# A change to a kernel

A Trainium2 kernel in Tile for eight cores. Each change is traced through the code before it is run; then its result is given, and at the end why.

## The inputs

From the reference program:

~~~python
kernel_name = 'mk_xattn_ffn_d1_seqx_r8_6848a2'
~~~

The reference program's inputs, by name, type and shape, before any split over the cores:

~~~text
x: bfloat16 [4, 256, 256]
ctx_1024: bfloat16 [4, 256, 128]
L0_xattn_in_proj_w: bfloat16 [256, 128]
L0_xattn_conv_w: bfloat16 [256, 4]
L0_xattn_conv_b: bfloat16 [256]
L0_xattn_x_proj_w: bfloat16 [40, 256]
L0_xattn_dt_proj_w: bfloat16 [256, 8]
L0_xattn_dt_proj_b: bfloat16 [256]
L0_xattn_A_log: bfloat16 [256, 16]
L0_xattn_D: bfloat16 [256]
L0_ffn_w_gate: bfloat16 [256, 8]
L0_ffn_w1: bfloat16 [8, 256, 512]
L0_ffn_w3: bfloat16 [8, 256, 512]
L0_ffn_w2: bfloat16 [8, 512, 256]
~~~

## The kernel

This version passes the check below.

~~~python
from contextlib import ExitStack
import concourse.bass as bass
import concourse.tile as tile
from concourse import mybir
from concourse.replica_groups import get_cc_xor_peer_info
F32 = mybir.dt.float32
BF16 = mybir.dt.bfloat16
ACT = mybir.ActivationFunctionType
ALU = mybir.AluOpType
GROUPS = [list(range(8))]
def input_shard_spec():
    ab = ("core_a", "core_b")
    return {
        "x": (ab, "hbm", None),
        "ctx_1024": (ab, None, None),
        "L0_xattn_dt_proj_w": ("hbm", None),
        "L0_xattn_dt_proj_b": ("hbm",),
        "L0_xattn_A_log": ("hbm", None),
        "L0_xattn_D": ("hbm",),
    }
BDVE = (0, 1)
WARM = (1, 0, 0, 0, 0, 0, 0, 0)
def kernel(tc: tile.TileContext, ins: dict, outs: list) -> None:
    nc = tc.nc
    eng = mybir.EngineType
    with (
        tc.sbuf_pool(name="const", bufs=1) as cp,
        tc.sbuf_pool(name="work", bufs=4) as wp,
        tc.manual_schedule(engines={eng.PE, eng.Activation, eng.DVE, eng.Pool, eng.SP}),
    ):
        with ExitStack() as ctx:
            _body(ctx, tc, nc, ins, outs[0], cp, wp)
def _body(ctx, tc, nc, ins, out, cp, wp):
    ctx_sb = cp.tile([128, 2, 128], BF16, name="ctx_sb")
    win_sb = cp.tile([128, 2, 128], BF16, name="win_sb")
    cw_sb = cp.tile([128, 2, 4], BF16, name="cw_sb")
    cb_sb = cp.tile([128, 2], BF16, name="cb_sb")
    xpw_sb = cp.tile([40, 256], BF16, name="xpw_sb")
    dtw_sb = cp.tile([128, 8], BF16, name="dtw_sb")
    dtb_sb = cp.tile([128, 1], BF16, name="dtb_sb")
    alog_sb = cp.tile([128, 16], BF16, name="alog_sb")
    d_sb = cp.tile([128, 1], BF16, name="d_sb")
    x_sb = cp.tile([128, 256], BF16, name="x_sb")
    wg_sb = cp.tile([128, 2, 8], BF16, name="wg_sb")
    w1_sb = cp.tile([128, 8, 2, 512], BF16, name="w1_sb")
    w3_sb = cp.tile([128, 8, 2, 512], BF16, name="w3_sb")
    w2_sb = cp.tile([128, 8, 4, 256], BF16, name="w2_sb")
    nc.sync.dma_start(out=cw_sb[:], in_=ins["L0_xattn_conv_w"].rearrange("(c p) k -> p c k", p=128))
    nc.sync.dma_start(out=win_sb[:], in_=ins["L0_xattn_in_proj_w"].rearrange("(c p) d -> p c d", p=128))
    nc.sync.dma_start(out=ctx_sb[:], in_=ins["ctx_1024"][0].rearrange("(c p) d -> p c d", p=128))
    nc.sync.dma_start(out=xpw_sb[:], in_=ins["L0_xattn_x_proj_w"][:])
    nc.sync.dma_start(out=dtw_sb[:], in_=ins["L0_xattn_dt_proj_w"][:])
    nc.sync.dma_start(out=x_sb[:], in_=ins["x"][0])
    nc.sync.dma_start(out=cb_sb[:], in_=ins["L0_xattn_conv_b"].rearrange("(c p) -> p c", p=128))
    ident = cp.tile([128, 128], BF16, name="ident")
    nc.gpsimd.memset(ident[:], 0.0)
    nc.gpsimd.affine_select(out=ident[:], in_=ident[:], compare_op=ALU.not_equal, fill=1.0, base=0,
                            pattern=[[-1, 128]], channel_multiplier=1)
    nident = cp.tile([128, 128], BF16, name="nident")
    nc.gpsimd.memset(nident[:], 0.0)
    nc.gpsimd.affine_select(out=nident[:], in_=nident[:], compare_op=ALU.not_equal, fill=-1.0, base=0,
                            pattern=[[-1, 128]], channel_multiplier=1)
    nc.sync.dma_start(out=alog_sb[:], in_=ins["L0_xattn_A_log"][:])
    nc.sync.dma_start(out=dtb_sb[:], in_=ins["L0_xattn_dt_proj_b"].rearrange("(p o) -> p o", o=1))
    nc.sync.dma_start(out=d_sb[:], in_=ins["L0_xattn_D"].rearrange("(p o) -> p o", o=1))
    nc.sync.dma_start(out=wg_sb[:], in_=ins["L0_ffn_w_gate"].rearrange("(k p) e -> p k e", p=128))
    for e in range(8):
        nc.sync.dma_start(out=w1_sb[:, e], in_=ins["L0_ffn_w1"][e].rearrange("(k p) i -> p k i", p=128))
        nc.sync.dma_start(out=w3_sb[:, e], in_=ins["L0_ffn_w3"][e].rearrange("(k p) i -> p k i", p=128))
        nc.sync.dma_start(out=w2_sb[:, e], in_=ins["L0_ffn_w2"][e].rearrange("(k p) i -> p k i", p=128))
    slide = cp.tile([128, 248], BF16, name="slide")
    zz = cp.tile([128, 240], BF16, name="zz")
    nc.vector.memset(zz[:], 0.0)
    nc.vector.memset(slide[:], 0.0)
    mhalf = cp.tile([128, 1], F32, name="mhalf")
    nc.vector.memset(mhalf[:], -0.5)
    eps = cp.tile([128, 1], F32, name="eps")
    nc.vector.memset(eps[:], 1e-5)
    hT = cp.tile([128, 260], BF16, name="hT")
    nc.vector.memset(hT[:, 0:4], 0.0)
    dA_bufs = []
    for i in range(4):
        t = cp.tile([128, 2, 256], F32, name=f"dA{i}")
        nc.vector.memset(t[:, :, 0:1], 0.0)
        dA_bufs.append(t)
    gsel = cp.tile([128, 16], BF16, name="gsel")
    e8m = cp.tile([128, 8], BF16, name="e8m")
    cwf = cp.tile([128, 2, 4], F32, name="cwf")
    recv_x = cp.tile([128, 128], BF16, name="recv_x")
    recv_o = [cp.tile([128, n, 256], BF16, name=f"recv_o{i}") for i, n in enumerate((3, 4))]
    for t in recv_o:
        nc.vector.memset(t[:], 0.0)
    scr = cp.tile([128, 1], F32, name="scr")
    nc.scalar.activation(scr[:], mhalf[:], ACT.Silu)
    sel = cp.tile([128, 16, 16, 8], BF16, name="sel")
    nc.gpsimd.tensor_copy(sel[:], nident[:].rearrange("p (g k) -> p g k", k=8).unsqueeze(2).to_broadcast([128, 16, 16, 8]))
    st0 = cp.tile([128, 6], F32, name="st0")
    mv0 = cp.tile([128, 2], F32, name="mv0")
    rs0 = cp.tile([128, 1], F32, name="rs0")
    ve0 = cp.tile([128, 1], F32, name="ve0")
    nb0 = cp.tile([128, 1], F32, name="nb0")
    sz = cp.tile([128, 256], BF16, name="sz")
    wk = cp.tile([128, 2, 4, 128], BF16, name="wk")
    dg = cp.tile([128, 2, 4, 128], BF16, name="dg")
    u = cp.tile([128, 2, 256], BF16, name="u")
    uo = cp.tile([128, 256], BF16, name="uo")
    xpT = cp.tile([128, 2, 40], BF16, name="xpT")
    dtT = cp.tile([8, 128], BF16, name="dtT")
    m_sb = cp.tile([128, 2, 128], BF16, name="m_sb")
    bw = cp.tile([128, 2, 2, 128], BF16, name="bw")
    am = cp.tile([128, 16, 8], BF16, name="am")
    arep = cp.tile([128, 16], F32, name="arep")
    dd = cp.tile([128, 128], BF16, name="dd")
    dd2 = cp.tile([128, 2, 256], BF16, name="dd2")
    bc = cp.tile([128, 2, 256], BF16, name="bc")
    pt = ctx.enter_context(tc.psum_pool(name="pt", bufs=2))
    def small(shape, dtype, name):
        return pt.tile(shape, dtype, name=name, tag="small")
    with tc.psum_pool(name="pro", bufs=1) as pp:
        ht_ps = pp.tile([128, 512], BF16, name="ht_ps")
        wk0_ps = [pp.tile([128, 256], F32, name=f"wk0_ps{i}") for i in range(2)]
        wk1_ps = pp.tile([128, 512], F32, name="wk1_ps")
        xc_ps = [pp.tile([128, 256], F32, name=f"xc_ps{c}") for c in range(2)]
        hT_ps, tp_ps = ht_ps[:, 0:256], ht_ps[:, 256:512]
        warm_ps = small([128, 512], F32, "warm_ps")
        def warm(n, cols):
            for _ in range(n):
                nc.tensor.matmul(warm_ps[:, 0:cols], lhsT=zz[:, 0:128], rhs=zz[:, 0:cols], start=True, stop=True)
        warm(11, 240)
        warm(3, 64)
        mv_ps = small([128, 2, 256], F32, "mv_ps")
        v_ps = mv_ps[:, 1, :]
        with nc.allow_low_precision(reason="0/1 selector"):
            nc.vector.tensor_reduce(out=slide[:, 120:128], in_=ident[:].rearrange("p (n k) -> p k n", k=8),
                                    axis=mybir.AxisListType.X, op=ALU.add)
            nc.vector.tensor_reduce(out=gsel[:], in_=ident[:].rearrange("p (g k) -> p g k", k=8),
                                    axis=mybir.AxisListType.X, op=ALU.add)
        nc.vector.tensor_copy(e8m[:], slide[:, 120:128])
        for c in range(2):
            nc.vector.tensor_tensor(out=dg[:, c], in0=ident[:].unsqueeze(1).to_broadcast([128, 4, 128]),
                                    in1=cw_sb[:, c, :].unsqueeze(2).to_broadcast([128, 4, 128]), op=ALU.mult)
        for i in range(2):
            nc.tensor.matmul(wk0_ps[i][:], lhsT=win_sb[:, 0, :], rhs=dg[:, 0, 2 * i:2 * i + 2].rearrange("p k e -> p (k e)"), start=True, stop=True)
        for c in range(2):
            nc.tensor.transpose(ht_ps[:, c * 128:(c + 1) * 128], ctx_sb[:, c, :], ident[:])
        nc.scalar.copy(wk[:, 0, 0:2].rearrange("p k e -> p (k e)"), wk0_ps[0][:])
        nc.vector.tensor_copy(wk[:, 0, 2:4].rearrange("p k e -> p (k e)"), wk0_ps[1][:])
        nc.scalar.copy(hT[:, 3:259], hT_ps)
        nc.tensor.matmul(wk1_ps[:], lhsT=win_sb[:, 1, :], rhs=dg[:, 1].rearrange("p k e -> p (k e)"), start=True, stop=True)
        nc.tensor.transpose(ht_ps[0:8, 384:512], dtw_sb[:], ident[:])
        nc.scalar.copy(dtT[:], ht_ps[0:8, 384:512])
        nc.vector.tensor_copy(wk[:, 1].rearrange("p k e -> p (k e)"), wk1_ps[:])
        nc.vector.bn_stats(out=st0[:], in_=x_sb[:])
        nc.vector.bn_aggr(out=mv0[:], in_=st0[:])
        nc.vector.tensor_scalar(out=ve0[:], in0=mv0[:, 1:2], scalar1=1e-5, scalar2=None, op0=ALU.add)
        nc.gpsimd.tensor_tensor(out=rs0[:], in0=ve0[:], in1=mhalf[:], op=ALU.pow)
        pid = nc.vector.partition_id()
        half = nc.vector.snap(pid % 2)
        other = nc.vector.snap(1 - half)
        for c in range(2):
            for k in range(4):
                nc.tensor.matmul(xc_ps[c][:], lhsT=wk[:, c, k, :], rhs=hT[:, k:k + 256], start=(k == 0), stop=(k == 3))
            nc.scalar.activation(u[:, c, :], xc_ps[c][:], ACT.Silu, bias=cb_sb[:, c:c + 1])
        for i in range(2):
            nc.tensor.matmul(mv_ps[:, 0, i * 128:(i + 1) * 128], lhsT=xpw_sb[0:8, i * 128:(i + 1) * 128], rhs=dtT[:], start=True, stop=True)
        nc.vector.tensor_copy(m_sb[:].rearrange("p c e -> p (c e)"), mv_ps[:, 0, :])
        for c in range(2):
            nc.tensor.transpose(ht_ps[:, 256 + c * 40:256 + (c + 1) * 40], xpw_sb[:, c * 128:(c + 1) * 128], ident[0:40, 0:40])
        nc.vector.tensor_copy(xpT[:].rearrange("p c k -> p (c k)"), tp_ps[:, 0:80])
        for c in range(2):
            nc.vector.tensor_scalar(out=bw[:, c, 0].rearrange("p (n k) -> p n k", k=8),
                                    in0=xpT[:, c, 8:24].unsqueeze(2).to_broadcast([128, 16, 8]), scalar1=-1.0, scalar2=None, op0=ALU.mult)
            nc.vector.tensor_copy(bw[:, c, 1].rearrange("p (n k) -> p n k", k=8),
                                  xpT[:, c, 24:40].unsqueeze(2).to_broadcast([128, 16, 8]))
        for c in range(2):
            nc.tensor.matmul(v_ps, lhsT=m_sb[:, c, :], rhs=u[:, c, :], start=(c == 0), stop=(c == 1))
        nc.vector.tensor_copy(uo[:], u[:, bass.ds(half, 1), :])
        nc.scalar.activation(dd2[:, 0, :], v_ps, ACT.Softplus, bias=dtb_sb[:])
        bc_ps = small([128, 2, 256], F32, "bc_ps")
        for t in range(2):
            for c in range(2):
                nc.tensor.matmul(bc_ps[:, t, :], lhsT=bw[:, c, t, :], rhs=u[:, c, :], start=(c == 0), stop=(c == 1))
        nc.vector.tensor_tensor(out=am[:], in0=alog_sb[:].unsqueeze(2).to_broadcast([128, 16, 8]),
                                in1=e8m[:].unsqueeze(1).to_broadcast([128, 16, 8]), op=ALU.mult)
        nc.vector.tensor_copy(bc[:], bc_ps[:])
        a_ps = small([128, 16], F32, "a_ps")
        nc.tensor.matmul(a_ps[:], lhsT=am[:].rearrange("p n k -> p (n k)"), rhs=gsel[:], start=True, stop=True)
        nc.vector.tensor_tensor(out=dd2[:, 1, :], in0=dd2[:, 0, :], in1=uo[:], op=ALU.mult)
        nc.scalar.activation(arep[:], a_ps[:], ACT.Exp)
    with tc.psum_pool(name="pbig", bufs=3) as pbig:
        y_ps = small([128, 256], F32, "y_ps")
        reps, cs_t, pend, done_y = {}, {}, [], 0
        def emit_rep(q):
            reps[q] = [pbig.tile([128, 2, 256], F32, name=f"rep{t}") for t in range(2)]
            for t in range(2):
                for i in range(2):
                    nc.tensor.matmul(reps[q][t][:, i, :], lhsT=sel[:, 2 * q + i].rearrange("p n k -> p (n k)"),
                                     rhs=dd2[:, t, :], start=True, stop=True)
        def emit_y(q):
            for i in range(2):
                g = 2 * q + i
                nc.tensor.matmul(y_ps[:], lhsT=slide[:, 120 - 8 * g:248 - 8 * g], rhs=cs_t[q][:, i, :],
                                 start=False, stop=(g == 15))
        def emit_cmul(q, e, gs=(0, 2)):
            if q not in cs_t:
                cs_t[q] = wp.tile([128, 2, 256], BF16, name="cs", bufs=8)
            n = gs[1] - gs[0]
            e.tensor_tensor(out=cs_t[q][:, gs[0]:gs[1], :], in0=s_ts[q][:, gs[0]:gs[1], :],
                            in1=bc[:, 1, :].unsqueeze(1).to_broadcast([128, n, 256]), op=ALU.mult)
        def warm(n, cols):
            for _ in range(n):
                nc.tensor.matmul(warm_ps[:, 0:cols], lhsT=ident[:], rhs=w1_sb[:, 0, 0, 0:cols], start=True, stop=True)
        emit_rep(0)
        emit_rep(1)
        emit_rep(2)
        du_t, b_ts, s_ts = {}, {}, {}
        def emit_du(q):
            du_t[q] = wp.tile([128, 2, 256], BF16, name="du")
            nc.scalar.copy(du_t[q][:], reps[q][1][:])
        def emit_dA(q):
            for i in range(2):
                g = 2 * q + i
                nc.scalar.activation(dA_bufs[q % 4][:, i, 1:256], reps[q][0][:, i, 1:256], ACT.Exp, scale=arep[:, g:g + 1])
        def emit_b(q):
            b_ts[q] = wp.tile([128, 2, 256], BF16, name="b_t")
            (nc.vector if q in BDVE else nc.gpsimd).tensor_tensor(
                out=b_ts[q][:], in0=reps[q][1][:] if q in BDVE else du_t[q][:], in1=bc[:, 0, :].unsqueeze(1).to_broadcast([128, 2, 256]), op=ALU.mult)
        def emit_scan(q):
            s_ts[q] = wp.tile([128, 2, 256], BF16, name="s", bufs=8)
            nc.vector.tensor_tensor_scan(out=s_ts[q][:].rearrange("p g l -> p (g l)"),
                                         data0=dA_bufs[q % 4][:].rearrange("p g l -> p (g l)"),
                                         data1=b_ts[q][:].rearrange("p g l -> p (g l)"), initial=0.0, op0=ALU.mult, op1=ALU.add)
        emit_b(0)
        emit_b(1)
        emit_dA(0)
        emit_dA(1)
        emit_du(2)
        emit_rep(3)
        emit_du(3)
        warm_ps = small([128, 512], F32, "warm_ps")
        pool_order = {0: (2, 3), 1: (4,), 2: (5,), 3: (6, "C1"), 4: (7, "C2"), 5: ("C3",)}
        dve_c = {1: (0,), 4: (4,), 5: (5,), 6: (6,), 7: (7,)}
        y_order = {2: (0,), 4: (1,), 5: (4,), 6: (2, 5), 7: (3,)}
        for q in range(8):
            if q == 1:
                nc.vector.tensor_tensor(out=dd[:], in0=ident[:], in1=d_sb[:].to_broadcast([128, 128]), op=ALU.mult)
                xp = cp.tile([128, 2, 128], BF16, name="xp")
                for i, h in ((0, half), (1, other)):
                    nc.vector.tensor_copy(xp[:, i, :], x_sb[:, bass.ds(h * 128, 128)])
                nc.vector.tensor_scalar(out=nb0[:], in0=mv0[:, 0:1], scalar1=rs0[:], scalar2=-1.0, op0=ALU.mult, op1=ALU.mult)
                nc.tensor.matmul(y_ps[:], lhsT=dd[:], rhs=uo[:], start=True, stop=False)
            emit_scan(q)
            for it in pool_order.get(q, ()):
                if isinstance(it, str):
                    emit_cmul(int(it[1]), nc.gpsimd, (0, 1) if it == "C3" else (0, 2))
                else:
                    if it not in du_t:
                        if it not in reps:
                            emit_rep(it)
                        emit_du(it)
                    emit_b(it)
            if q + 2 < 8:
                if q + 2 not in reps:
                    emit_rep(q + 2)
                emit_dA(q + 2)
            for p in dve_c.get(q, ()):
                emit_cmul(p, nc.vector)
            if q == 6:
                emit_cmul(3, nc.vector, (1, 2))
            if WARM[q]:
                warm(WARM[q], 512)
            for p in y_order.get(q, ()):
                emit_y(p)
        nc.scalar.activation(sz[:], x_sb[:], ACT.Silu, bias=nb0[:], scale=rs0[:])
        emit_y(6)
        emit_y(7)
    bk = ctx.enter_context(tc.psum_pool(name="bk", bufs=6))
    def bank(shape, name):
        return bk.tile(shape, F32, name=name, tag="bank")
    g_own = cp.tile([128, 128], BF16, name="g_own")
    g_oth = cp.tile([128, 128], BF16, name="g_oth")
    nc.vector.tensor_tensor(out=g_oth[:], in0=y_ps[:, bass.ds(other * 128, 128)], in1=sz[:, bass.ds(other * 128, 128)], op=ALU.mult)
    nc.vector.tensor_tensor(out=g_own[:], in0=y_ps[:, bass.ds(half * 128, 128)], in1=sz[:, bass.ds(half * 128, 128)], op=ALU.mult)
    res = [cp.tile([128, 128], BF16, name=f"res{i}") for i in range(2)]
    with tc.collective(replica_groups=GROUPS, shared_outs=[recv_x[:], recv_o[0][:], recv_o[1][:]], sems=3) as cc:
        sx, *so = cc.sems
        for arm in tc.SwitchCoreId([mybir.EngineType.Pool], n=128):
            peer = get_cc_xor_peer_info(arm.logical, 1)
            cc.remote_dma(recv_x[:], g_oth[:], remote_sem=sx, pid=peer.peer_pid, routing_id=peer.peer_routing_id, dma_engine_mask=peer.peer_dma_mask)
            cc.wait_inc(sx, bin(peer.peer_dma_mask).count("1"), acquire=[recv_x[:]])
        st1 = cp.tile([128, 2, 6], F32, name="st1")
        mv1 = cp.tile([128, 2], F32, name="mv1")
        rs1 = cp.tile([128, 1], F32, name="rs1")
        x2_ps = small([128, 2, 128], F32, "x2_ps")
        warm_ps = bank([128, 512], "warm_ps")
        def warm(n, cols):
            for _ in range(n):
                nc.tensor.matmul(warm_ps[:, 0:cols], lhsT=ident[:], rhs=w1_sb[:, 0, 0, 0:cols], start=True, stop=True)
        nc.tensor.matmul(x2_ps[:, 0, :], lhsT=ident[:], rhs=xp[:, 0, :], start=True, stop=False)
        nc.tensor.matmul(x2_ps[:, 0, :], lhsT=g_own[:], rhs=ident[:], start=False, stop=True)
        nc.vector.bn_stats(out=st1[:, 0, :], in_=x2_ps[:, 0, :])
        nc.tensor.matmul(x2_ps[:, 1, :], lhsT=ident[:], rhs=xp[:, 1, :], start=True, stop=False)
        warm(3, 128)
        nc.tensor.matmul(x2_ps[:, 1, :], lhsT=recv_x[:], rhs=ident[:], start=False, stop=True)
        nc.vector.bn_stats(out=st1[:, 1, :], in_=x2_ps[:, 1, :])
        nc.vector.bn_aggr(out=mv1[:], in_=st1[:])
        nc.scalar.activation(rs1[:], mv1[:, 1:2], ACT.Abs_reciprocal_sqrt, bias=eps[:])
        scr2 = cp.tile([128, 1], F32, name="scr2")
        nc.scalar.activation(scr2[:], mhalf[:], ACT.Silu)
        xn = cp.tile([128, 256], BF16, name="xn")
        nc.vector.tensor_scalar(out=xn[:], in0=x2_ps[:].rearrange("p i e -> p (i e)"), scalar1=mv1[:, 0:1], scalar2=rs1[:], op0=ALU.subtract, op1=ALU.mult)
        warm(12, 128)
        xt_ps = small([128, 2, 128], BF16, "xt_ps")
        xT = cp.tile([128, 2, 128], BF16, name="xT")
        for k in range(2):
            nc.tensor.transpose(xt_ps[:, k, :], xn[:, k * 128:(k + 1) * 128], ident[:])
        warm(4, 128)
        nc.vector.tensor_copy(xT[:, bass.ds(half, 1), :], xt_ps[:, 0, :].unsqueeze(1))
        nc.vector.tensor_copy(xT[:, bass.ds(other, 1), :], xt_ps[:, 1, :].unsqueeze(1))
        x2 = cp.tile([128, 256], F32, name="x2")
        for i, h in ((0, half), (1, other)):
            nc.vector.tensor_copy(x2[:, bass.ds(h * 128, 128)], x2_ps[:, i, :])
        a_t, b_t, hh_t = {}, {}, {}
        acc = [None, None]
        def up(e, js=(0, 1, 2, 3)):
            n = len(js) * 128
            a_t[e, js] = bank([128, n], "a")
            b_t[e, js] = bank([128, n], "b")
            for t, w in ((a_t, w1_sb), (b_t, w3_sb)):
                for i, j in enumerate(js):
                    for k in range(2):
                        nc.tensor.matmul(t[e, js][:, i * 128:(i + 1) * 128], lhsT=w[:, e, k, j * 128:(j + 1) * 128],
                                         rhs=xT[:, k, :], start=(k == 0), stop=(k == 1))
        def act(e, js=(0, 1, 2, 3)):
            n = len(js) * 128
            sa = wp.tile([128, n], BF16, name=f"sa{n}")
            nc.scalar.activation(sa[:], a_t[e, js][:], ACT.Silu)
            hh = cp.tile([128, n], BF16, name=f"hh{e}_{js[0]}")
            nc.vector.tensor_tensor(out=hh[:], in0=b_t[e, js][:], in1=sa[:], op=ALU.mult)
            for i, j in enumerate(js):
                hh_t[e, j] = hh[:, i * 128:(i + 1) * 128]
        def down(e, h, pool=small):
            cols = slice(h * 128, (h + 1) * 128)
            o_ps = bank([128, 128], "o") if pool is bank else small([128, 128], F32, "o_ps")
            for j in range(4):
                nc.tensor.matmul(o_ps[:], lhsT=hh_t[e, j], rhs=w2_sb[:, e, j, cols], start=(j == 0), stop=(j == 3))
            src = x2[:, cols] if e == 0 else acc[h][:]
            acc[h] = res[h] if e == 7 else wp.tile([128, 128], F32, name=f"acc{h}")
            nc.vector.scalar_tensor_tensor(out=acc[h][:], in0=o_ps[:], scalar=wt[:, e:e + 1], in1=src, op0=ALU.mult, op1=ALU.add)
        lg_ps = small([128, 8], F32, "lg_ps")
        for k in range(2):
            nc.tensor.matmul(lg_ps[:], lhsT=xT[:, k, :], rhs=wg_sb[:, k, :], start=(k == 0), stop=(k == 1))
        th = cp.tile([128, 8], F32, name="th")
        nc.scalar.activation(th[:], lg_ps[:], ACT.Tanh, scale=1.0 / 30.0)
        up(0)
        m8 = cp.tile([128, 8], F32, name="m8")
        nc.vector.max(out=m8[:], in_=th[:])
        nm = cp.tile([128, 1], F32, name="nm")
        nc.vector.tensor_scalar(out=nm[:], in0=m8[:, 0:1], scalar1=-15.0, scalar2=None, op0=ALU.mult)
        t2 = cp.tile([128, 8], F32, name="t2")
        nc.scalar.activation(t2[:], th[:], ACT.Tanh, scale=15.0, bias=nm[:])
        act(0)
        den = cp.tile([128, 8], F32, name="den")
        nc.vector.tensor_scalar(out=den[:], in0=t2[:], scalar1=-1.0, scalar2=1.0, op0=ALU.mult, op1=ALU.add)
        nc.vector.reciprocal(out=den[:], in_=den[:])
        pr = cp.tile([128, 8], F32, name="pr")
        psum_ = cp.tile([128, 1], F32, name="psum_")
        nc.vector.scalar_tensor_tensor(out=pr[:], in0=t2[:], scalar=1.0, in1=den[:], op0=ALU.add, op1=ALU.mult, accum_out=psum_[:])
        rp = cp.tile([128, 1], F32, name="rp")
        nc.vector.reciprocal(out=rp[:], in_=psum_[:])
        mk = cp.tile([128, 8], F32, name="mk")
        nc.vector.tensor_scalar(out=mk[:], in0=th[:], scalar1=m8[:, 1:2], scalar2=rp[:], op0=ALU.is_ge, op1=ALU.mult)
        wt = cp.tile([128, 8], F32, name="wt")
        nc.vector.tensor_tensor(out=wt[:], in0=mk[:], in1=pr[:], op=ALU.mult)
        up(1)
        act(1)
        up(2)
        for e in range(2, 7):
            act(e)
            down(e - 2, 0)
            down(e - 2, 1)
            if e < 6:
                up(e + 1)
        up(7, (0, 1))
        up(7, (2, 3))
        act(7, (0, 1))
        down(5, 0)
        down(5, 1)
        act(7, (2, 3))
        down(6, 0, bank)
        down(6, 1, bank)
        down(7, 0)
        down(7, 1, bank)
        for arm in tc.SwitchCoreId([mybir.EngineType.Pool], n=128):
            r = arm.logical % 8
            base = arm.logical - r
            if r:
                to = get_cc_xor_peer_info(arm.logical, r)
                far = int(r >= 4)
                for h in range(2):
                    cc.remote_dma(recv_o[far][:, r - (4 if far else 1), h * 128:(h + 1) * 128], res[h][:], remote_sem=so[far],
                                  pid=to.peer_pid, routing_id=to.peer_routing_id, dma_engine_mask=to.peer_dma_mask)
            else:
                for far, ranks in enumerate((range(1, 4), range(4, 8))):
                    total = sum(bin(get_cc_xor_peer_info(base + i, i).peer_dma_mask).count("1") for i in ranks)
                    cc.wait_inc(so[far], 2 * total, acquire=[recv_o[far][:]])
    ov = out.rearrange("b (h p) d -> p (b h) d", p=128)
    nc.sync.dma_start(out=ov[:, 1:4, :], in_=recv_o[0][:])
    nc.sync.dma_start(out=ov[:, 4:8, :], in_=recv_o[1][:])
    for h in range(2):
        nc.scalar.dma_start(out=ov[:, 0, h * 128:(h + 1) * 128], in_=res[h][:])
~~~

## The check

Each version is built for the chip and then run in the instruction-level simulator with its race detector on. The run must end, and the outputs must be finite and agree with the reference within bounds. A version can fail by a data race, a semaphore race, a deadlock, NaN or inf, wrong values, a read of memory that it has not written, or a refusal by the build. The simulator fills memory that was never written with NaN and refuses most reads of bytes that still belong to an earlier tile. Tile gives a tile its slot at its first write; tiles of one tag take their slots in the order in which the code first writes them, while other ready work may be reordered; a deadlock over slots is found when the kernel is built. The race detector takes semaphore waits and drains, with what follows from them, as order. Queue order serves between TensorE's matmuls and transposes, except in the row-tile case below; on another engine it does not order a compute instruction's write after an earlier compute instruction's read, whatever the distance. It also counts as data races, when nothing orders them, two engines on one PSUM bank and 32-partition quadrant, reads included; two matmuls from different row tiles of one tiling mode into one bank and quadrant; and two Pool instructions in which different Q7 cores both read or both write the same 16 partitions, the cores being counted from each operand's start partition. A wait on an engine's compute instruction covers its earlier compute instructions. Most reads of SBUF or PSUM bytes last written under another tensor's name are refused, padding included.

## Change 1, to the kernel above

~~~diff
--- before.py
+++ after.py
@@ -19,6 +19,7 @@
         "L0_xattn_D": ("hbm",),
     }
 BDVE = (0, 1)
+WPRO = (4, 4)
 WARM = (1, 0, 0, 0, 0, 0, 0, 0)
 def kernel(tc: tile.TileContext, ins: dict, outs: list) -> None:
     nc = tc.nc
@@ -88,8 +89,9 @@
     cwf = cp.tile([128, 2, 4], F32, name="cwf")
     recv_x = cp.tile([128, 128], BF16, name="recv_x")
     recv_o = [cp.tile([128, n, 256], BF16, name=f"recv_o{i}") for i, n in enumerate((3, 4))]
-    for t in recv_o:
-        nc.vector.memset(t[:], 0.0)
+    pid = nc.vector.partition_id()
+    half = nc.vector.snap(pid % 2)
+    other = nc.vector.snap(1 - half)
     scr = cp.tile([128, 1], F32, name="scr")
     nc.scalar.activation(scr[:], mhalf[:], ACT.Silu)
     sel = cp.tile([128, 16, 16, 8], BF16, name="sel")
@@ -154,9 +156,8 @@
         nc.vector.bn_aggr(out=mv0[:], in_=st0[:])
         nc.vector.tensor_scalar(out=ve0[:], in0=mv0[:, 1:2], scalar1=1e-5, scalar2=None, op0=ALU.add)
         nc.gpsimd.tensor_tensor(out=rs0[:], in0=ve0[:], in1=mhalf[:], op=ALU.pow)
-        pid = nc.vector.partition_id()
-        half = nc.vector.snap(pid % 2)
-        other = nc.vector.snap(1 - half)
+        for t in recv_o:
+            nc.gpsimd.memset(t[:], 0.0)
         for c in range(2):
             for k in range(4):
                 nc.tensor.matmul(xc_ps[c][:], lhsT=wk[:, c, k, :], rhs=hT[:, k:k + 256], start=(k == 0), stop=(k == 3))
@@ -172,6 +173,7 @@
                                     in0=xpT[:, c, 8:24].unsqueeze(2).to_broadcast([128, 16, 8]), scalar1=-1.0, scalar2=None, op0=ALU.mult)
             nc.vector.tensor_copy(bw[:, c, 1].rearrange("p (n k) -> p n k", k=8),
                                   xpT[:, c, 24:40].unsqueeze(2).to_broadcast([128, 16, 8]))
+        warm(WPRO[0], 128)
         for c in range(2):
             nc.tensor.matmul(v_ps, lhsT=m_sb[:, c, :], rhs=u[:, c, :], start=(c == 0), stop=(c == 1))
         nc.vector.tensor_copy(uo[:], u[:, bass.ds(half, 1), :])
@@ -180,19 +182,20 @@
         for t in range(2):
             for c in range(2):
                 nc.tensor.matmul(bc_ps[:, t, :], lhsT=bw[:, c, t, :], rhs=u[:, c, :], start=(c == 0), stop=(c == 1))
+        warm(WPRO[1], 128)
         nc.vector.tensor_tensor(out=am[:], in0=alog_sb[:].unsqueeze(2).to_broadcast([128, 16, 8]),
                                 in1=e8m[:].unsqueeze(1).to_broadcast([128, 16, 8]), op=ALU.mult)
+        a_ps = mv_ps[:, 0, 0:16]
+        nc.tensor.matmul(a_ps, lhsT=am[:].rearrange("p n k -> p (n k)"), rhs=gsel[:], start=True, stop=True)
+        nc.vector.tensor_tensor(out=dd2[:, 1, :], in0=dd2[:, 0, :], in1=uo[:], op=ALU.mult)
         nc.vector.tensor_copy(bc[:], bc_ps[:])
-        a_ps = small([128, 16], F32, "a_ps")
-        nc.tensor.matmul(a_ps[:], lhsT=am[:].rearrange("p n k -> p (n k)"), rhs=gsel[:], start=True, stop=True)
-        nc.vector.tensor_tensor(out=dd2[:, 1, :], in0=dd2[:, 0, :], in1=uo[:], op=ALU.mult)
-        nc.scalar.activation(arep[:], a_ps[:], ACT.Exp)
+        nc.scalar.activation(arep[:], a_ps, ACT.Exp)
     with tc.psum_pool(name="pbig", bufs=3) as pbig:
         y_ps = small([128, 256], F32, "y_ps")
         reps, cs_t, pend, done_y = {}, {}, [], 0
-        def emit_rep(q):
+        def emit_rep(q, order=(0, 1)):
             reps[q] = [pbig.tile([128, 2, 256], F32, name=f"rep{t}") for t in range(2)]
-            for t in range(2):
+            for t in order:
                 for i in range(2):
                     nc.tensor.matmul(reps[q][t][:, i, :], lhsT=sel[:, 2 * q + i].rearrange("p n k -> p (n k)"),
                                      rhs=dd2[:, t, :], start=True, stop=True)
@@ -211,8 +214,8 @@
             for _ in range(n):
                 nc.tensor.matmul(warm_ps[:, 0:cols], lhsT=ident[:], rhs=w1_sb[:, 0, 0, 0:cols], start=True, stop=True)
         emit_rep(0)
-        emit_rep(1)
-        emit_rep(2)
+        emit_rep(1, (1, 0))
+        emit_rep(2, (1, 0))
         du_t, b_ts, s_ts = {}, {}, {}
         def emit_du(q):
             du_t[q] = wp.tile([128, 2, 256], BF16, name="du")
~~~

### Trace

1. The hunks, in order.
 - `WPRO = (4, 4)`: a new constant.
 - The DVE `memset` of both `recv_o` tiles goes. `pid`, `half`, `other` are now computed in its place on `nc.vector`.
 - The old `pid` lines go. `nc.gpsimd.memset(t[:], 0.0)` for both `recv_o` tiles stands after the `pow`.
 - `warm(WPRO[0], 128)` is added before the `v_ps` matmuls. It writes the prologue `warm_ps`, tag "small".
 - `warm(WPRO[1], 128)` is added after the `bc_ps` matmuls, on the same tile.
 - `a_ps` becomes `mv_ps[:, 0, 0:16]` instead of its own "small" tile. The `bc` copy moves below the `dd2[:, 1, :]` product.
 - `emit_rep` gains `order`. Calls 1 and 2 use `(1, 0)`.

2. Register values. `half = nc.vector.snap(pid % 2)` runs earlier on the same engine. Its first use as an offset is `u[:, bass.ds(half, 1), :]` in the `uo` copy on DVE, far later. The later uses (`xp`, `g_oth`, `g_own`, `xT`, `x2`) are on DVE also. Nothing between rewrites these values, so the move is harmless.

3. The `recv_o` memset on Pool. The tiles are SBUF, BF16, [128, 3, 256] and [128, 4, 256]; the Trainium skill's GPSIMD page lists `memset` among that engine's operations, and no PSUM is involved. Does the write still precede the remote arrivals? `shared_outs=[recv_x[:], recv_o[0][:], recv_o[1][:]]` declares these tiles to the collective, so their last local writer is tracked under the same names. Both memsets start at partition 0, so the same Q7 core writes the same 16 partitions in each, and no overlap between Q7 cores arises. The Pool neighbours are the `pow` into `rs0` and later `emit_b` products, on other tiles. No fault shows here.

4. The order in `emit_rep`. Both tiles of a trip are made in one list, tags "rep0" and "rep1", three slots each. Trips 0, 1, 2 fill slots 0, 1, 2 of each tag. With `(1, 0)` the first writes of rep1 come before rep0, yet each tag still sees trips 0, 1, 2 in order. `emit_rep(3)` uses `(0, 1)` and needs slot 0 of each tag, freed by `emit_dA(0)` and `emit_b(0)`, both issued earlier. The rhs `dd2[:, t, :]` has been written for both t before. pbig takes 6 banks, with pt's 2 that makes 8, as before.

5. The `a_ps` alias. `mv_ps` is [128, 2, 256] F32 = 2048 bytes, one bank. Columns 0 to 255 held the `m_sb` source, and 256 to 511 hold `v_ps`. The a matmul has `start=True`, which clears written-bits over the bank on all quadrants, but the `v_ps` accumulation closed with `stop=(c == 1)` earlier on PE, so no open group loses its sum. The data of `v_ps` stay. The Softplus read of `v_ps` on ScalarE shares the bank with the a matmul; Tile orders same-bank accesses of two engines. Data are sound, but the life of `mv_ps` now runs to the a matmul and to the `Exp` that reads `a_ps`.

6. The slots of tag "small". The pool is `pt = ctx.enter_context(tc.psum_pool(name="pt", bufs=2))`, so there are two slots. In order of first write within the prologue:
 - `warm_ps`, first written by `warm(11, 240)`: slot 0.
 - `mv_ps`, first written by the `mv_ps[:, 0, ...]` matmuls: slot 1.
 - `bc_ps`, first written by the `bc_ps[:, t, :]` matmuls: needs slot 0 or slot 1 back.
 Before the change `warm_ps` had its last access in `warm(3, 64)`, so slot 0 was free by then. `a_ps` then took slot 1 after Softplus.

7. Which tile does the added `warm` write? The function in scope is the prologue one, `nc.tensor.matmul(warm_ps[:, 0:cols], lhsT=zz[:, 0:128], rhs=zz[:, 0:cols], ...)`. It looks up `warm_ps` in `_body` at call time; the next assignment, `warm_ps = small([128, 512], F32, "warm_ps")`, is in the pbig block, later. So both added calls write the first `warm_ps`. `zz` is 240 wide and 128 columns are asked for, in bounds. `warm(WPRO[0], 128)` stands ahead of `bc_ps`, so taken alone it would only lengthen `warm_ps` slightly and close.

8. Does `warm(WPRO[1], 128)` close in the same way? PE's program order there is:
 - 2 `v_ps` matmuls
 - 4 `bc_ps` matmuls
 - 4 matmuls into `warm_ps`
 - the `a_ps` matmul into `mv_ps`
 A tile's release depends on all its accessors. Slot 0 comes free only after the 4 `warm_ps` matmuls. Slot 1 comes free only after the `a_ps` matmul and the `Exp` that reads it. The first `bc_ps` matmul needs one of the two slots.

9. Could the scheduler issue the `warm_ps` matmuls ahead of `bc_ps`? `tc.manual_schedule(engines={eng.PE, ...})` names PE, so its stream is kept as written. The `bc_ps` matmul at the head waits for a release that stands behind it on the same queue. For slot 0 the cycle is bc matmul → release of `warm_ps` → warm matmul → queue behind bc matmul. For slot 1 it is bc matmul → release of `mv_ps` → a matmul → queue behind bc matmul. Each cycle closes entirely on PE, whatever the other engines do.

10. Is there another slot? The pro pool has 6 banks (`ht_ps`, two `wk0_ps`, `wk1_ps`, two `xc_ps`), pt has 2, which makes all 8; and "small" tiles may only use pt's two. All of "small" is therefore held by `warm_ps` and `mv_ps`. Either change alone would leave one slot: with the old `a_ps`, slot 1 would come free after Softplus; without the second warm call, slot 0 would. The two together take both.

11. The moved `bc` copy. It follows `dd2[:, 1, :]`, which reads `dd2[:, 0, :]` and `uo`, written by Softplus and DVE. Readers of `bc` are `emit_b` and `emit_cmul`, later still. This adds no failure of its own.

12. Weighing. Data, bounds and operands hold in every hunk examined. The one fault is the slot cycle of steps 8 to 10: it does not depend on timing and is met when slots are assigned, before any run. The forecast is a deadlock over the two "small" slots, found when the kernel is built.

Verdict before the run: it deadlocks (chance of passing: 3 in 100).

### Result

The version deadlocked.

~~~text
concourse.bass_interp.DeadlockException: Deadlock detected!
Tile bc_ps_288 (needed by I-289, InstMatmult from kernel.py::184) is waiting for a slot of tag 'small' of pool 'pt' (bufs=2); all of that tag's slots are held by mv_ps_237, warm_ps_222.
If the tiles on a line above must be live at the same time, raise bufs= for their tag or give some of them another tag.
Core 0, ins I-290, InstMatmult from kernel.py::184 deadlocked waiting for instruction I-289, InstMatmult from kernel.py::184 to start in instruction I-290
Core 0, ins I-291, InstMatmult from kernel.py::184 deadlocked waiting for instruction I-290, InstMatmult from kernel.py::184 to start in instruction I-291
Core 0, ins I-293, InstMatmult from kernel.py::130 deadlocked waiting for instruction I-292, InstMatmult from kernel.py::184 to start in instruction I-293
Core 0, ins I-294, InstMatmult from kernel.py::130 deadlocked waiting for instruction I-293, InstMatmult from kernel.py::130 to start in instruction I-294
Core 0, ins I-295, InstMatmult from kernel.py::130 deadlocked waiting for instruction I-294, InstMatmult from kernel.py::130 to start in instruction I-295
Core 0, ins I-298, InstMatmult from kernel.py::189 deadlocked waiting for instruction I-296, InstMatmult from kernel.py::130 to start in instruction I-298
Core 0, ins I-300, InstTensorCopy from kernel.py::191 deadlocked waiting for instruction I-292, InstMatmult from kernels/tile_ow
~~~

## Trying a fix

Steps 8 to 10 found this: bc_ps_288, first written by I-289 at line 184, needs a slot that warm_ps_222 and mv_ps_237 hold for the PE matmuls queued behind it at lines 130 and 189. The last message line is cut. Retargeting the second warm-up keeps both additions.

~~~diff
--- before.py
+++ after.py
@@ -183,5 +183,6 @@
             for c in range(2):
                 nc.tensor.matmul(bc_ps[:, t, :], lhsT=bw[:, c, t, :], rhs=u[:, c, :], start=(c == 0), stop=(c == 1))
-        warm(WPRO[1], 128)
+        for _ in range(WPRO[1]):
+            nc.tensor.matmul(wk1_ps[:, 0:128], lhsT=zz[:, 0:128], rhs=zz[:, 0:128], start=True, stop=True)
         nc.vector.tensor_tensor(out=am[:], in0=alog_sb[:].unsqueeze(2).to_broadcast([128, 16, 8]),
                                 in1=e8m[:].unsqueeze(1).to_broadcast([128, 16, 8]), op=ALU.mult)
~~~

The prologue warm_ps now ends before the v_ps matmuls, so bc_ps gets its slot while mv_ps keeps the other until Exp. The four moved matmuls write wk1_ps, whose only reader, the DVE copy into wk, comes earlier; no bank is added. Later y_ps and the second warm_ps take the slots that bc_ps and mv_ps release. The remaining risk is a hidden fault in the shared mv_ps bank or the Pool memsets of recv_o; both look ordered. Chance of passing: 90 in 100.

The patched version passed the check.

The run confirms that retargeting the second warm-up ends the deadlock and that the shared `mv_ps` bank and the Pool memsets of `recv_o` pass the check together; the patched version was not run on a chip. The patch cures the fault and keeps both added warm-ups. It gives up only an earlier release of `wk1_ps`, now held through four more PE matmuls. No hunk was tested alone.

## Why change 1 failed

A tile's slot comes back only when all its accessors are done, and PE, listed in `tc.manual_schedule`, keeps the written order. So with `bufs=2` a third 'small' tile needs one holder none of whose uses stands behind its first write or waits, through any engine, for work that does. The rule comes from the message and from Tile's release. Before the change `warm_ps` ended with `warm(3, 64)`, which left its slot for `bc_ps`.

On a chip. The build stops while the instructions are being ordered, so no program exists and nothing reaches a chip.

The trace in hindsight. The forecast was right. Steps 6, 8 and 9 decided it and hold.

Step 10's "with the old `a_ps`, slot 1 would come free after Softplus" holds against the code, since Softplus would be the last access of `mv_ps`; that variant was not run. Its other half, that without the second warm call "slot 0 would", agrees with the patched version, which keeps the `mv_ps` alias and moves that call's matmuls off `warm_ps`.

The doubts closed in steps 3 to 5 and 11 are settled in the checker's terms only, and together: the patched version keeps the Pool `memset`, the `emit_rep` order, the `a_ps` alias and the later `bc` copy.

To carry over. When a change adds a late use of an old PSUM tile or aliases a new result into one, list every tile of that tag with its first and last access in engine order, and check that at each first write some slot can be released without any access that stands behind that write on its in-order queue, or that waits, through any engine, for work that does.
